# A change to a kernel

A Trainium2 kernel in Tile for eight cores. Each change is traced through the code before it is run; then its result is given, and at the end why.

## The inputs

From the reference program:

~~~python
kernel_name = 'mk_sandwich_d1_jaxref_r4_a4320f'
~~~

The reference program's inputs, by name, type and shape, before any split over the cores:

~~~text
L0_attn_x: bfloat16 [4, 1024, 256]
L0_attn_c_attn_w: bfloat16 [768, 256]
L0_attn_c_attn_b: bfloat16 [768]
L0_attn_q2l_w: bfloat16 [32, 16]
L0_attn_q2l_b: bfloat16 [32]
L0_attn_kv2l_w: bfloat16 [32, 16]
L0_attn_kv2l_b: bfloat16 [32]
L0_attn_l2o_w: bfloat16 [16, 32]
L0_attn_l2o_b: bfloat16 [16]
L0_attn_wqk_w: bfloat16 [32, 32]
L0_attn_wqk_b: bfloat16 [32]
L0_attn_cproj_w: bfloat16 [256, 256]
L0_attn_cproj_b: bfloat16 [256]
L0_ffn_w_qkv: bfloat16 [256, 768]
L0_ffn_w_o: bfloat16 [256, 256]
L0_ffn_g1: bfloat16 [256]
L0_ffn_b1: bfloat16 [256]
L0_ffn_wg: bfloat16 [256, 8]
L0_ffn_w1: bfloat16 [8, 256, 1024]
L0_ffn_bb1: bfloat16 [8, 1024]
L0_ffn_w2: bfloat16 [8, 1024, 256]
L0_ffn_bb2: bfloat16 [8, 256]
L0_ffn_g2: bfloat16 [256]
L0_ffn_b2: bfloat16 [256]
~~~

## The kernel

This version passes the check below.

~~~python
import contextlib
import ml_dtypes
import numpy as np
import concourse.bass as bass
from concourse import mybir
from concourse.kernels.custom_comms.operand import DstId, remote_transfer
from concourse.libnrt import PhysicalAddress, get_dma_mask_from_physical, logical_to_physical_core_id
BF = mybir.dt.bfloat16
F32 = mybir.dt.float32
ACT = mybir.ActivationFunctionType
ALU = mybir.AluOpType
I32 = mybir.dt.int32
AX = mybir.AxisListType
P = 128
NEG = -1.0e30
RC_MIN, RC_MAX = 1.0e-33, 1.0e30
SHIFTS = (-30.0, 0.0)
def input_shard_spec():
    return {"L0_attn_x": (("core_a", "core_b"), None, None)}
def _consts():
    bf = ml_dtypes.bfloat16
    cols, names, off = [], {}, 0
    def add(name, a):
        nonlocal off
        full = np.zeros((P, a.shape[1]), np.float32)
        full[: a.shape[0]] = a
        names[name] = (off, a.shape[0], a.shape[1])
        off += a.shape[1]
        cols.append(full)
    i = np.arange(P)
    add("ident", np.eye(P))
    add("i32rep", np.tile(np.eye(32), (1, 8)))
    isl = np.zeros((32, P))
    isl[:, 0:32] = np.eye(32)
    isl[:, 64:96] = np.eye(32)
    add("islot", isl)
    add("bm32", np.kron(np.eye(8), np.ones((16, 32))))
    for p in range(2):
        wm = np.zeros((P, P))
        ks = np.zeros((P, P))
        for s in range(2):
            h = 2 * p + s
            wm[32 * h : 32 * h + 32, 64 * s : 64 * s + 64] = 1.0
            ks[32 * h : 32 * h + 32, 64 * s : 64 * s + 32] = np.eye(32)
        add(f"wm{p}", wm)
        add(f"ks{p}", ks)
    ncrit = off
    mqk = np.where(i[None, :] <= i[:, None], 0.0, NEG)
    add("mask", mqk)
    add("ones", np.ones((P, P)))
    add("i16rep", np.tile(np.eye(16), (1, 8)))
    add("bm16", np.kron(np.eye(8), np.ones((16, 16))))
    cb = np.concatenate(cols, 1).astype(bf)
    L, T = 32, 1024
    inv = (1.0 / 10000.0 ** (np.arange(0, L, 2, dtype=np.float32) / np.float32(L))).astype(np.float32)
    fr = np.outer(np.arange(T, dtype=np.float32), inv).astype(np.float32)
    cos = np.repeat(np.cos(fr), 2, -1).T
    sin = np.repeat(np.sin(fr), 2, -1).T
    rot = np.zeros((32, 32))
    for a in range(16):
        rot[2 * a, 2 * a + 1] = -1.0
        rot[2 * a + 1, 2 * a] = 1.0
    rotT = np.kron(np.eye(4), rot.T)
    kb = np.zeros((P, 1))
    kb[32] = kb[96] = 1.0
    c4, s4 = np.tile(cos, (4, 1)), np.tile(sin, (4, 1))
    cf = np.concatenate([rotT, kb, c4[:, :512], s4[:, :512], c4[:, 512:], s4[:, 512:]], 1).astype(np.float32)
    return cb, names, ncrit, cf
def _phys(logical, node):
    return logical_to_physical_core_id(logical, node, trn_type="TRN2")
def kernel(tc, ins, outs):
    nc = tc.nc
    out = outs[0]
    cb_np, cnames, ncrit, cf_np = _consts()
    cb_d = nc.inline_tensor(cb_np, name="const_bf")
    cf_d = nc.inline_tensor(cf_np, name="const_f32")
    pid = nc.partition_id()
    hh = pid % 2
    V, S, G, PE = nc.vector, nc.scalar, nc.gpsimd, nc.tensor
    mm = PE.matmul
    with contextlib.ExitStack() as st:
        cp = st.enter_context(tc.tile_pool(name="cp", bufs=1))
        wp = st.enter_context(tc.tile_pool(name="wp", bufs=2))
        ptp = st.enter_context(tc.tile_pool(name="ptp", bufs=2))
        ps_d = st.enter_context(tc.tile_pool(name="ps_d", bufs=2, space=bass.MemoryType.PSUM))
        ps_m = st.enter_context(tc.tile_pool(name="ps_m", bufs=3, space=bass.MemoryType.PSUM))
        ps_o = st.enter_context(tc.tile_pool(name="ps_o", bufs=1, space=bass.MemoryType.PSUM))
        def psm(shape, dt=F32, name="m"):
            return ps_m.tile(shape, dt, tag="m", name=name)
        def psd(shape, dt=F32, name="d"):
            return ps_d.tile(shape, dt, tag="d", name=name)
        pss = psm
        turn = [0]
        def psr(shape, dt=F32, name="s"):
            turn[0] += 1
            return (psd if turn[0] % 5 > 2 else psm)(shape, dt, name)
        def load(shape, src, dt=BF, eng=None, name=None):
            t = cp.tile(shape, dt, name=name)
            (eng or nc.sync).dma_start(out=t[:], in_=src)
            return t
        col = lambda n: ins["L0_attn_" + n].rearrange("(n o) -> n o", o=1)
        xr = ins["L0_attn_x"][0].rearrange("(t p) c -> p t c", p=P)
        cb = cp.tile([P, cb_np.shape[1]], BF, name="cb")
        nc.sync.dma_start(out=cb[:, 0:ncrit], in_=cb_d[:, 0:ncrit])
        q2l = load([32, 16], ins["L0_attn_q2l_w"][:, :], name="q2l", eng=nc.scalar)
        kv2l = load([32, 16], ins["L0_attn_kv2l_w"][:, :], name="kv2l", eng=nc.scalar)
        x_sb = cp.tile([P, 8, 256], BF, name="x_sb")
        nc.sync.dma_start(out=x_sb[:, 0:4, :], in_=xr[:, 0:4, :])
        wqk = load([32, 32], ins["L0_attn_wqk_w"][:, :], name="wqk", eng=nc.scalar)
        C = {k: cb[0:r, o : o + n] for k, (o, r, n) in cnames.items()}
        caw = ins["L0_attn_c_attn_w"].rearrange("(j n) c -> n j c", j=3)
        wn = cp.tile([P, 3, 256], BF, name="wn")
        nc.sync.dma_start(out=wn[:], in_=caw[bass.ds(hh * 128, 128), :, :])
        cf = cp.tile([P, cf_np.shape[1]], F32, tag="late", name="cf")
        bqkv = cp.tile([P, 3], BF, name="bqkv")
        cab = ins["L0_attn_c_attn_b"].rearrange("(j n) -> n j", j=3)
        nc.scalar.dma_start(out=bqkv[:], in_=cab[bass.ds(hh * 128, 128), :])
        lb = cp.tile([32, 4], BF, name="lb")
        for j, n in enumerate(("q2l_b", "kv2l_b", "wqk_b")):
            nc.scalar.dma_start(out=lb[:, j : j + 1], in_=col(n))
        nc.sync.dma_start(out=cf[:, 0:129], in_=cf_d[:, 0:129])
        nc.sync.dma_start(out=cf[:, 129:1153], in_=cf_d[:, 129:1153])
        l2o = load([16, 32], ins["L0_attn_l2o_w"][:, :], name="l2o", eng=nc.scalar)
        nc.scalar.dma_start(out=lb[0:16, 3:4], in_=col("l2o_b"))
        nc.sync.dma_start(out=x_sb[:, 4:8, :], in_=xr[:, 4:8, :])
        nc.sync.dma_start(out=cb[:, ncrit:], in_=cb_d[:, ncrit:])
        nc.sync.dma_start(out=cf[:, 1153:2177], in_=cf_d[:, 1153:2177])
        tabs = [(cf[:, 129:641], cf[:, 641:1153]), (cf[:, 1153:1665], cf[:, 1665:2177])]
        rotT, kb1 = cf[:, 0:128], cf[:, 128:129]
        cpw = cp.tile([P, 2, 2, 128], BF, name="cpw")
        cproj = ins["L0_attn_cproj_w"].rearrange("(o p) c -> p o c", p=P)
        nc.sync.dma_start(out=cpw[:, :, 0, :], in_=cproj[:, :, bass.ds(hh * 128, 128)])
        nc.sync.dma_start(out=cpw[:, :, 1, :], in_=cproj[:, :, bass.ds((1 - hh) * 128, 128)])
        row = lambda n: ins["L0_" + n].rearrange("(o n) -> o n", o=1).to_broadcast([P, 256])
        vecs = cp.tile([P, 4, 256], BF, name="vecs")
        cpb = cp.tile([1, 512], BF, name="cpb")
        for j in range(2):
            nc.sync.dma_start(out=cpb[:, 256 * j : 256 * j + 256], in_=ins["L0_attn_cproj_b"].rearrange("(o n) -> o n", o=1))
        wqkv = ins["L0_ffn_w_qkv"].rearrange("(k p) (j n) -> p k j n", p=P, j=3)
        w2n = cp.tile([P, 2, 3, 128], BF, name="w2n")
        for k in range(2):
            nc.sync.dma_start(out=w2n[:, k], in_=wqkv[:, k, :, bass.ds(hh * 128, 128)])
        wo = cp.tile([P, 2, 256], BF, name="wo")
        nc.sync.dma_start(out=wo[:, 0, :], in_=ins["L0_ffn_w_o"][bass.ds(hh * 128, 128), :])
        nc.sync.dma_start(out=wo[:, 1, :], in_=ins["L0_ffn_w_o"][bass.ds((1 - hh) * 128, 128), :])
        for j, n in enumerate(("g1", "b1", "g2", "b2")):
            nc.sync.dma_start(out=vecs[:, j, :], in_=row("ffn_" + n))
        wg = load([P, 2, 8], ins["L0_ffn_wg"].rearrange("(k p) e -> p k e", p=P), name="wg")
        bb1n = load([64, 128], ins["L0_ffn_bb1"].rearrange("e (f p) -> (e f) p", p=P), name="bb1n")
        bb2 = load([8, 256], ins["L0_ffn_bb2"][:, :], name="bb2")
        w1 = cp.tile([P, 8, 2, 1024], BF, name="w1")
        w2 = cp.tile([P, 8, 8, 256], BF, name="w2")
        for e in range(8):
            nc.sync.dma_start(out=w1[:, e], in_=ins["L0_ffn_w1"][e].rearrange("(k p) f -> p k f", p=P))
            nc.sync.dma_start(out=w2[:, e], in_=ins["L0_ffn_w2"][e].rearrange("(k p) n -> p k n", p=P))
        nhalf = cp.tile([P, 8], F32, name="nhalf")
        G.memset(nhalf[:], -0.5)
        wqkT2 = cp.tile([32, 2, 64], BF, name="wqkT2")
        G.memset(wqkT2[:], 0.0)
        yo1 = [cp.tile([P, 512], BF, name=f"yo1_{c}") for c in range(2)]
        yo2 = [cp.tile([P, 256], BF, name=f"yo2_{c}") for c in range(2)]
        gath = nc.dram_tensor("gath", [2, 4, 512, 256], BF)
        tcc = st.enter_context(
            tc.collective(
                replica_groups=[list(range(8))],
                shared_outs=[t[:] for t in (*yo1, *yo2)] + [gath[:, :, :, :]],
                sems=6,
            )
        )
        sems = tcc.sems
        def arms(fn):
            for arm in tc.SwitchCoreId([mybir.EngineType.Pool], n=256):
                fn(arm, arm.logical % 8)
        def send(arm, rank_to, sem, src, dst):
            tgt = _phys(arm.logical - arm.logical % 8 + rank_to, arm.node_id_4)
            mask = get_dma_mask_from_physical(arm.pa.phys, tgt)
            pa = PhysicalAddress.from_phys(tgt)
            tcc.remote_dma_fused(
                [
                    remote_transfer(
                        dst_ids=[DstId(rid=pa.rid, pnc=pa.pnc)],
                        dma_engine_mask=mask,
                        remote_sem=sem.sem,
                        src=src,
                        dst=dst,
                    )
                ]
            )
            return bin(mask).count("1")
        def ln_stats(src_list, pool=False):
            n = len(src_list)
            mv = wp.tile([P, 4, 2], F32, tag="mv", bufs=4, name="mv")
            rs = wp.tile([P, 4], F32, tag="rs", bufs=4, name="rs")
            for i, s in enumerate(src_list):
                bs = wp.tile([P, 6], F32, tag="bs", bufs=4, name="bs")
                V.bn_stats(out=bs[:], in_=s)
                V.bn_aggr(out=mv[:, i, :], in_=bs[:])
            if pool:
                G.tensor_scalar(out=rs[:, 0:n], in0=mv[:, 0:n, 1], scalar1=1e-5, scalar2=None, op0=ALU.add)
                G.tensor_tensor(out=rs[:, 0:n], in0=rs[:, 0:n], in1=nhalf[:, 0:n], op=ALU.pow)
                return mv, rs
            v = wp.tile([P, 4], F32, tag="nv", name="nv")
            u = wp.tile([P, 4], I32, tag="nu", name="nu")
            w = wp.tile([P, 4], F32, tag="nw", name="nw")
            V.tensor_scalar(out=v[:, 0:n], in0=mv[:, 0:n, 1], scalar1=1e-5, scalar2=None, op0=ALU.add)
            V.tensor_scalar(out=u[:, 0:n], in0=v[:, 0:n].bitcast(I32), scalar1=1, scalar2=None, op0=ALU.logical_shift_right)
            V.tensor_scalar(out=w[:, 0:n], in0=mv[:, 0:n, 1], scalar1=1e-5, scalar2=-0.5, op0=ALU.add, op1=ALU.mult)
            V.tensor_scalar(out=rs[:, 0:n].bitcast(I32), in0=u[:, 0:n], scalar1=-1, scalar2=0x5F3759DF, op0=ALU.mult, op1=ALU.add)
            r, v, w = rs[:, 0:n], v[:, 0:n], w[:, 0:n]
            for _ in range(2):
                V.tensor_tensor(out=v, in0=r, in1=r, op=ALU.mult)
                V.tensor_tensor(out=v, in0=v, in1=w, op=ALU.mult)
                V.scalar_tensor_tensor(out=r, in0=v, scalar=1.5, in1=r, op0=ALU.add, op1=ALU.mult)
            return mv, rs
        def norm(dst, src, mv, rs, i, eng=None):
            (eng or V).tensor_scalar(out=dst, in0=src, scalar1=mv[:, i, 0:1], scalar2=rs[:, i : i + 1], op0=ALU.subtract, op1=ALU.mult)
        def trans4(dst, srcs, ps=None):
            t = (ps or psr)([P, 512], BF)
            for i, s in enumerate(srcs):
                PE.transpose(t[:, i * 128 : i * 128 + 128], s, C["ident"])
            V.tensor_copy(out=dst, in_=t[:, 0 : 128 * len(srcs)])
        xnTs = []
        def norm1_stats(c):
            return ln_stats([x_sb[:, 4 * c + i, :] for i in range(4)], pool=c == 0)
        def norm1(c, stats=None):
            mv, rs = stats or norm1_stats(c)
            xn = wp.tile([P, 4, 256], BF, tag="xn", name="xn")
            for i in range(4):
                norm(xn[:, i, :], x_sb[:, 4 * c + i, :], mv, rs, i)
            xnT = wp.tile([P, 2, 512], BF, tag="xT", name="xnT")
            for k in range(2):
                trans4(xnT[:, k, :], [xn[:, i, k * 128 : k * 128 + 128] for i in range(4)])
            xnTs.append(xnT)
        def transpose_to(dst, src, r, n):
            t = psr([P, P], BF)
            PE.transpose(t[0:n, 0:r], src, C["ident"][0:r, 0:r])
            V.tensor_copy(out=dst, in_=t[0:n, 0:r])
        def rep(src, r, n, k):
            t = cp.tile([r, k, n], BF, name=nc.make_name("rep", add_next_id=True))
            V.tensor_copy(out=t[:], in_=src.unsqueeze(1).to_broadcast([r, k, n]))
            return t
        def blk(lhs, rhs, mask, n, name):
            t = psr([P, 256])
            mm(t[:, 0:n], lhs, rhs, start=True, stop=True)
            o = cp.tile([P, n], BF, name=name)
            V.tensor_tensor(out=o[:], in0=t[:, 0:n], in1=mask, op=ALU.mult)
            return o
        wall = cp.tile([P, 4, 2, 256], BF, tag="wall", name="wall")
        def comb(j, b, n, name):
            o = wall[:, 2 * j] if n == 256 else cp.tile([P, 2, n], BF, name=name)
            r = wall[:, 2 * j + 1] if n == 256 else None
            t = psr([P, 2, 256])
            for k in range(2):
                mm(t[:, k, 0:n], wn[:, j, k * 128 : k * 128 + 128], b[:], start=True, stop=True)
            V.tensor_copy(out=o if n == 256 else o[:], in_=t[:, :, 0:n])
            if r is not None:
                tv = t[:].rearrange("p k (a two) -> p (k a) two", two=2)
                rv = r.rearrange("p k (a two) -> p (k a) two", two=2)
                S.mul(out=rv[:, :, 0], in_=tv[:, :, 1], mul=-1.0)
                S.copy(out=rv[:, :, 1], in_=tv[:, :, 0])
            return o, r
        f2 = lambda t: t[:].rearrange("p a b -> p (a b)")
        q1 = [cp.tile([P, 8, 512], BF, tag=f"q{c}", name=f"q1_{c}") for c in range(2)]
        def clear(c):
            for b in range(2):
                G.memset(q1[c][64 * b : 64 * b + 64, 1 - b : 8 : 2, :], 0.0)
        ka1 = cp.tile([P, 4, 1024], BF, name="ka1")
        va1 = cp.tile([P, 8, 8, 17], BF, name="va1")
        q2 = {}
        k2 = {}
        va2 = cp.tile([P, 8, 8, 17], BF, name="va2")
        def qk1(c, m):
            cs = slice(c * 512, c * 512 + 512)
            xnT = xnTs[c]
            for qk, (wa, wb) in enumerate(((wqT, wqTr), (wkT, wkTr))):
                ts = []
                for w, tab, bias in ((wa, tabs[c][0], ba), (wb, tabs[c][1], bb)):
                    t = psm([P, 512], name="pj")
                    for k in range(2):
                        mm(t[:], w[:, k, m * 128 : m * 128 + 128], xnT[:, k, :], start=(k == 0), stop=(k == 1))
                    tt = wp.tile([P, 512], BF, tag="rt", bufs=3, name="rt")
                    j = 2 * qk + m
                    V.scalar_tensor_tensor(out=tt[:], in0=t[:], scalar=bias[:, j : j + 1], in1=tab, op0=ALU.add, op1=ALU.mult)
                    ts.append(tt)
                if c == 0:
                    t = psd([P, 2, 512], name="pj2")
                for p in range(2):
                    w = wsp[p][:] if qk == 0 else C[f"ks{p}"]
                    o = psm([P, 512], name="pj2") if c else t[:, p, :]
                    mm(o[:] if c else o, w, ts[0][:], start=True, stop=False)
                    mm(o[:] if c else o, w, ts[1][:], start=False, stop=True)
                    if c and qk:
                        V.tensor_scalar(out=ka1[:, 2 * m + p, cs], in0=o[:], scalar1=kb1, scalar2=None, op0=ALU.add)
                    elif c:
                        for e in range(2):
                            r = slice(64 * e, 64 * e + 64)
                            V.tensor_scalar(out=q1[c][r, 4 * m + 2 * p + e, :], in0=o[r, :], scalar1=qb[r, :], scalar2=None, op0=ALU.add)
                if c:
                    continue
                if qk:
                    S.activation(out=ka1[:, 2 * m : 2 * m + 2, cs], in_=t[:], func=ACT.Identity, bias=kb1)
                else:
                    for e in range(2):
                        r = slice(64 * e, 64 * e + 64)
                        S.activation(out=q1[c][r, 4 * m + e : 4 * m + 4 : 2, :], in_=t[r], func=ACT.Identity, bias=qb[r, :])
        def v1(c):
            t = psr([P, 4, 128], name="v1")
            for i in range(4):
                for k in range(2):
                    mm(t[:, i, :], xnTs[c][:, k, i * 128 : i * 128 + 128], wvT[:, k, :], start=(k == 0), stop=(k == 1))
            V.tensor_tensor(
                out=va1[:, 4 * c : 4 * c + 4, :, 0:16],
                in0=t[:].rearrange("p i (h d) -> p i h d", d=16),
                in1=bvb[:].rearrange("p (h d) -> p h d", d=16).unsqueeze(1).to_broadcast([P, 4, 8, 16]),
                op=ALU.add,
            )
        class Attn:
            def __init__(self, q, k, va, scale, bias, shift):
                self.q, self.k, self.va, self.scale = q, k, va, scale
                self.shift = shift
                self.bias = bias
                self.yr = {}
                self.bad = {}
            def maxima(self, c, p0, nh=4):
                ng = c + 1
                for h2 in range(0, nh, 2):
                    mx = wp.tile([P, 4, 2, 2], F32, tag="mx", name="mx")
                    for i in range(4):
                        for g in range(ng):
                            n = min(512, (4 * c + i + 1) * 128 - 512 * g)
                            tl = []
                            for e in range(2):
                                j = h2 + e
                                t = pss([P, 512], name="sr")
                                tl.append(t)
                                mm(t[:, 0:n], self.q(c, p0, j, 0)[:, i * 128 : i * 128 + 128], self.k(p0, j, 0)[:, g * 512 : g * 512 + n], start=True, stop=True, skip_group_check=True)
                            for e, t in enumerate(tl):
                                if g == c:
                                    V.tensor_tensor(out=t[:, n - 128 : n], in0=t[:, n - 128 : n], in1=C["mask"], op=ALU.add)
                                V.tensor_reduce(out=mx[:, i, e, g : g + 1], in_=t[:, 0:n], axis=AX.X, op=ALU.max)
                            yield
                    nm = wp.tile([P, 4, 2], BF, tag="nm", name="nm")
                    V.tensor_reduce(out=nm[:], in_=mx[:, :, :, 0:ng], axis=AX.X, op=ALU.max, negate=True)
                    t = pss([2, 512], BF, name="nmT")
                    for i in range(4):
                        PE.transpose(t[:, i * 128 : i * 128 + 128], nm[:, i, :], C["ident"])
                    mr = wp.tile([2, 512], BF, tag="mr", name="mr")
                    V.tensor_copy(out=mr[:], in_=t[:])
                    for e in range(2):
                        nc.sync.dma_start(out=self.shift(c, p0, h2 + e), in_=mr[e : e + 1, :])
            def probs(self, c, p0, nh=4, check=True):
                va = self.va
                if c not in self.yr:
                    self.yr[c] = wp.tile([P, 4, 128], BF, tag="yr", name="yr")
                yr = self.yr[c]
                nf = 4 * c
                W = nf * 512 + 1280
                doff = [nf * 512 + o for o in (0, 512, 896, 1152)]
                po = ps_o.tile([P, 4, nh, 17], F32, tag="o", name="po")
                for h2 in range(0, nh, 2):
                    pt = ptp.tile([P, 2, 4 * 512 + 1280], BF, tag="pt", name="pt")
                    off = 0
                    groups = [[(kb, 0)] for kb in range(nf)] + [[(nf, 0)], [(nf + 1, 128)], [(nf + 2, 256), (nf + 3, 384)]]
                    for grp in groups:
                        ts = psd([P, 2, 512], name="st")
                        w = 0
                        for kb, q0 in grp:
                            n = 512 - q0
                            for e in range(2):
                                mm(
                                    ts[:, e, w : w + n],
                                    self.k(p0, h2 + e, 1)[:, kb * 128 : kb * 128 + 128],
                                    self.q(c, p0, h2 + e, 1)[:, q0:512],
                                    start=True,
                                    stop=True,
                                    skip_group_check=True,
                                )
                            w += n
                        S.activation(out=pt[:, :, off : off + w], in_=ts[:, :, 0:w], func=ACT.Exp, scale=self.scale, bias=self.bias)
                        off += w
                        yield
                    for j in range(4):
                        d = pt[:, :, doff[j] : doff[j] + 128]
                        G.affine_select(out=d, in_=d, pattern=[[0, 2], [1, 128]], compare_op=ALU.is_ge, fill=0.0, base=0, channel_multiplier=-1)
                    for e in range(2):
                        for i in range(4):
                            for kb in range(nf + i + 1):
                                o = kb * 512 + i * 128 if kb < nf else doff[kb - nf] + (i - (kb - nf)) * 128
                                mm(po[:, i, h2 + e, :], pt[:, e, o : o + 128], at(va[:, kb], 2 * p0 + h2 + e), start=(kb == 0), stop=(kb == nf + i))
                rc = wp.tile([P, 4, nh], F32, tag="rc", name="rc")
                V.reciprocal(out=rc[:], in_=po[:, :, :, 16])
                if check:
                    bad = self.bad[c, p0] = wp.tile([P, 4 * nh], BF, tag="bad", bufs=4, name="bad")
                    b1 = wp.tile([P, 4 * nh], BF, tag="bad1", name="bad1")
                    r = rc[:].rearrange("p i h -> p (i h)")
                    V.tensor_scalar(out=b1[:], in0=r, scalar1=RC_MIN, scalar2=None, op0=ALU.is_lt)
                    V.scalar_tensor_tensor(out=bad[:], in0=r, scalar=RC_MAX, in1=b1[:], op0=ALU.is_gt, op1=ALU.add)
                V.tensor_tensor(
                    out=yr[:, :, bass.ds(p0 * 32, 16 * nh)].rearrange("p i (h d) -> p i h d", d=16),
                    in0=po[:, :, :, 0:16],
                    in1=rc[:].unsqueeze(3).to_broadcast([P, 4, nh, 16]),
                    op=ALU.mult,
                )
        shc = cp.tile([P, 2], F32, name="shc")
        for j in range(2):
            G.memset(shc[:, j : j + 1], SHIFTS[j])
        def at(ap, i):
            return ap[:, i, :] if isinstance(i, int) else ap[:, bass.ds(i, 1), :].rearrange("p o n -> p (o n)")
        def shift1(c, p0, j):
            b = 64 * (j % 2) + 32
            return at(q1[c][b : b + 1], 2 * p0 + j)
        rows2 = lambda j, e: slice(32 * j, 32 * j + 16 + e)
        A1 = Attn(
            lambda c, p0, j, e: at(q1[c], 2 * p0 + j), lambda p0, j, e: at(ka1, p0 + j // 2), va1,
            float(32.0**-0.5), shc[:, 0:1], shift1,
        )
        A2 = Attn(
            lambda c, p0, j, e: q2[c][rows2(j, e), p0 // 2, :], lambda p0, j, e: k2[0][rows2(j, e), p0 // 2, :], va2,
            0.25, shc[:, 1:2], None,
        )
        def staged2(c, p0):
            n = 512 * (c + 1)
            hg = bass.ds(p0 // 2, 1)
            qs = wp.tile([64, 512], BF, tag="qs", bufs=1, name="qs")
            ks = wp.tile([64, 1024], BF, tag="ks", bufs=1, name="ks")
            def copy(rows):
                V.tensor_copy(out=qs[:].unsqueeze(1), in_=q2[c][rows, hg, :])
                V.tensor_copy(out=ks[:, 0:n].unsqueeze(1), in_=k2[0][rows, hg, 0:n])
            with tc.If(p0 % 2 == 0) as low:
                copy(slice(0, 64))
            with low.Else():
                copy(slice(64, 128))
            a = Attn(
                lambda c, p0, j, e: qs[rows2(j, e), :], lambda p0, j, e: ks[rows2(j, e), :], va2,
                0.25, shc[:, 1:2], lambda c, p0, j: qs[32 * j + 16 : 32 * j + 17, :],
            )
            a.yr = A2.yr
            return a
        x1o = cp.tile([P, 2, 2, 256], F32, name="x1o")
        late = {}
        M = {}
        def mid_send(c):
            yr = A1.yr[c]
            yT = wp.tile([P, 512], BF, tag="yT", name="yT")
            trans4(yT[:], [yr[:, i, :] for i in range(4)], psm)
            zs = []
            for i2 in range(2):
                t = (pss if c else psm)([P, 2, 256], name="z")
                mm(t[:].rearrange("p i n -> p (i n)"), C["ones"][0:1, :], cpb[:], start=True, stop=True, skip_group_check=True)
                zs.append(t)
            cnt = []
            arms(lambda arm, r: cnt.append(send(arm, r ^ 1, sems[c], yT[:], yo1[c][:])))
            tcc.wait_inc(sems[c], cnt[0], acquire=[yo1[c][:]])
            M[c] = (zs, yT)
        def norm4(c, dst, src, mv, rs):
            for i in range(4):
                norm(dst[:, i, :], src[i], mv, rs, i)
        def mid_ln(c):
            zt, yT = M[c]
            x1 = wp.tile([P, 4, 256], F32, tag="x1", bufs=1, name="x1")
            xb = wp.tile([P, 4, 256], BF, tag="xn", name="xb")
            zs = []
            for i in range(4):
                z = zt[i // 2][:, i % 2, :]
                j = slice(i * 128, i * 128 + 128)
                mm(z, yT[:, j], cpT[:, 0, :], start=False, stop=True, skip_group_check=True)
                mm(z, yo1[c][:, j], cpT[:, 1, :], start=False, stop=True, skip_group_check=True)
                zs.append(z)
            mv, rs = ln_stats(zs, pool=True)
            for i in (1, 3, 0, 2):
                norm(x1[:, i, :], zs[i], mv, rs, i)
                (G if i % 2 else V).tensor_tensor(out=x1[:, i, :], in0=x1[:, i, :], in1=x_sb[:, 4 * c + i, :], op=ALU.add)
            x1s = [x1[:, i, :] for i in range(4)]
            mv, rs = ln_stats(x1s, pool=True)
            norm4(c, xb, x1s, mv, rs)
            nc.sync.dma_start(out=x1o[:, c], in_=x1[:, bass.ds(hh * 2, 2), :])
            M[c] = xb
        def mid_qk(c):
            cs = slice(c * 512, c * 512 + 512)
            xb = M[c]
            xT = wp.tile([P, 2, 512], BF, tag="xT", name="xT")
            for k in range(2):
                trans4(xT[:, k, :], [xb[:, i, k * 128 : k * 128 + 128] for i in range(4)], psm)
            q2[c] = cp.tile([P, 2, 512], BF, tag=f"q{c}", name=f"q2_{c}")
            if c == 0:
                k2[0] = cp.tile([P, 2, 1024], BF, tag="wall", name="ka2")
            for j, dst in ((0, q2[c][:]), (1, k2[0][:, :, cs])):
                for m in range(2):
                    t = (pss if c else psm)([P, 512], name="q2")
                    for k in range(2):
                        mm(t[:], w2s[:, k, j, 4 * m : 4 * m + 4, :].rearrange("p h d -> p (h d)"), xT[:, k, :], start=(k == 0), stop=(k == 1))
                    if j:
                        V.tensor_scalar(out=dst[:, m, :], in0=t[:], scalar1=kb2[:], scalar2=None, op0=ALU.add)
                    else:
                        S.copy(out=dst[:, m, :], in_=t[:])
            M[c] = xT
        def mid_v(c):
            xT = M[c]
            t = psm([P, 4, 128], name="v2")
            for i in range(4):
                for k in range(2):
                    mm(t[:, i, :], xT[:, k, i * 128 : i * 128 + 128], w2n[:, k, 2, :], start=(k == 0), stop=(k == 1))
            V.tensor_copy(out=va2[:, 4 * c : 4 * c + 4, :, 0:16], in_=t[:].rearrange("p i (h d) -> p i h d", d=16))
        def mid_hs(c):
            if c == 0:
                late["hs"] = cp.tile([P, 2, 2, 256], F32, tag="late", name="hs")
            mv, rs = ln_stats([x1o[:, c, i, :] for i in range(2)])
            for i in range(2):
                norm(late["hs"][:, c, i, :], x1o[:, c, i, :], mv, rs, i)
        flag = cp.tile([1, 4], mybir.dt.int32, name="flag")
        def verify(n, A, c):
            t = psm([1, 32], name="nb")
            o = 0
            for p0 in range(4):
                b = A.bad.get((c, p0))
                if b is not None:
                    n_ = b.shape[1]
                    mm(t[:, o : o + n_], C["ones"][:, 0:1], b[:], start=True, stop=True)
                    o += n_
            V.tensor_reduce(out=flag[:, n : n + 1], in_=t[:], axis=AX.X, op=ALU.max)
        def guard(n, A, c):
            v = nc.values_load(flag[0:1, n : n + 1], min_val=0, max_val=256)
            with tc.If(v > 0):
                with tc.For_i(0, 4) as p0:
                    a = A if A is A1 else staged2(c, p0)
                    run(a.maxima(c, p0, 2), a.probs(c, p0, 2, check=False))
        hT = cp.tile([P, 2, 512], BF, name="hT")
        wt = cp.tile([P, 4, 8], F32, name="wt")
        gates = {}
        def post(c):
            yr = A2.yr[c]
            hs = late["hs"]
            yT = wp.tile([P, 512], BF, tag="yT", name="yT")
            trans4(yT[:], [yr[:, i, :] for i in range(4)], psm)
            cnt = []
            def fn(arm, r):
                o = 256 * (1 - r % 2)
                cnt.append(send(arm, r ^ 1, sems[2 + c], yT[:, o : o + 256], yo2[c][:]))
            arms(fn)
            own = wp.tile([P, 256], BF, tag="own", name="own")
            nc.sync.dma_start(out=own[:], in_=yT[:, bass.ds(hh * 256, 256)])
            tcc.wait_inc(sems[2 + c], cnt[0], acquire=[yo2[c][:]])
            for i in range(2):
                t = psm([P, 512], name="o")
                mm(t[:, 0:256], own[:, i * 128 : i * 128 + 128], wo[:, 0, :], start=True, stop=False)
                mm(t[:, 0:256], yo2[c][:, i * 128 : i * 128 + 128], wo[:, 1, :], start=False, stop=True)
                V.tensor_tensor(out=hs[:, c, i, :], in0=t[:, 0:256], in1=hs[:, c, i, :], op=ALU.add)
            mv, rs = ln_stats([hs[:, c, i, :] for i in range(2)], pool=(c == 1))
            lg = wp.tile([P, 2, 8], F32, tag="lg", name="lg")
            em = wp.tile([P, 2, 8], F32, tag="em", name="em")
            gates[c] = (lg, em)
            for i in range(2):
                h = hs[:, c, i, :]
                V.scalar_tensor_tensor(out=h, in0=h, scalar=mv[:, i, 0:1], in1=vecs[:, 0, :], op0=ALU.subtract, op1=ALU.mult)
                V.scalar_tensor_tensor(out=h, in0=h, scalar=rs[:, i : i + 1], in1=vecs[:, 1, :], op0=ALU.mult, op1=ALU.add)
                hb = wp.tile([P, 2, 256], BF, tag="hb", name="hb")
                V.tensor_copy(out=hb[:, 0, :], in_=h)
                V.tensor_tensor(out=hb[:, 1, :], in0=h, in1=hb[:, 0, :], op=ALU.subtract)
                q = (2 * c + i) * 128
                t = psm([P, 2, 2, 128], BF)
                for a in range(2):
                    for k in range(2):
                        PE.transpose(t[:, a, k, :], hb[:, a, k * 128 : k * 128 + 128], C["ident"])
                V.tensor_copy(out=hT[:, :, q : q + 128], in_=t[:, 0])
                hl = wp.tile([P, 2, 128], BF, tag="hl", name="hl")
                V.tensor_copy(out=hl[:], in_=t[:, 1])
                t = psm([P, 8])
                for k in range(2):
                    mm(t[:], hT[:, k, q : q + 128], wg[:, k, :], start=(k == 0), stop=False)
                for k in range(2):
                    mm(t[:], hl[:, k, :], wg[:, k, :], start=False, stop=(k == 1))
                V.tensor_copy(out=lg[:, i, :], in_=t[:])
                m8 = wp.tile([P, 8], F32, tag="m8", name="m8")
                V.max(out=m8[:], in_=lg[:, i, :])
                nm1 = wp.tile([P, 1], F32, tag="nm1", name="nm1")
                V.tensor_scalar(out=nm1[:], in0=m8[:, 0:1], scalar1=m8[:, 1:2], scalar2=-0.5, op0=ALU.add, op1=ALU.mult)
                V.tensor_scalar(out=em[:, i, :], in0=lg[:, i, :], scalar1=m8[:, 1:2], scalar2=0.5, op0=ALU.is_ge, op1=ALU.mult)
                V.tensor_scalar(out=lg[:, i, :], in0=lg[:, i, :], scalar1=nm1[:], scalar2=None, op0=ALU.add)
        def gate(c):
            hs = late["hs"]
            lg, em = gates[c]
            e = wp.tile([P, 2, 8], F32, tag="e", name="e")
            S.activation(out=e[:], in_=lg[:], func=ACT.Tanh)
            V.scalar_tensor_tensor(out=wt[:, 2 * c : 2 * c + 2, :], in0=e[:], scalar=1.0, in1=em[:], op0=ALU.add, op1=ALU.mult)
            for i in range(2):
                h = hs[:, c, i, :]
                w_ = wt[:, 2 * c + i, :]
                wb = wp.tile([P, 8], BF, tag="wb", name="wb")
                V.tensor_copy(out=wb[:], in_=w_)
                t = pss([8, P], BF)
                PE.transpose(t[:], wb[:], C["ident"])
                wT = wp.tile([8, P], BF, tag="wT", name="wT")
                V.tensor_copy(out=wT[:], in_=t[:])
                t = pss([P, 256])
                mm(t[:], wT[:], bb2[:], start=True, stop=True)
                V.tensor_tensor(out=h, in0=t[:], in1=h, op=ALU.add)
        def steps(g, n):
            for _ in range(n):
                next(g, None)
        def run(*gens):
            for g in gens:
                for _ in g:
                    pass
        def merge(a, b, na, nb):
            live = [(a, na), (b, nb)]
            while live:
                for g, n in list(live):
                    for _ in range(n):
                        if next(g, live) is live:
                            live.remove((g, n))
                            break
        def chain(*gens):
            for g in gens:
                yield from g
        def once(*fns):
            for fn in fns:
                fn()
                yield
        with tc.manual_schedule(engines={mybir.EngineType.PE, mybir.EngineType.DVE, mybir.EngineType.Pool}):
            clear(0)
            rq = rep(q2l[:], 32, 16, 8)
            rk = rep(kv2l[:], 32, 16, 8)
            bq = blk(f2(rq), C["i32rep"], C["bm32"], 256, "bq")
            stats = norm1_stats(0)
            clear(1)
            bk = blk(f2(rk), C["i32rep"], C["bm32"], 256, "bk")
            wqT, wqTr = comb(0, bq, 256, "wqT")
            wkT, wkTr = comb(1, bk, 256, "wkT")
            norm1(0, stats)
            wqkT = cp.tile([32, 32], BF, name="wqkT")
            transpose_to(wqkT[:], wqk[:], 32, 32)
            V.tensor_copy(out=wqkT2[:, :, 0:32], in_=wqkT[:].unsqueeze(1).to_broadcast([32, 2, 32]))
            ba = cp.tile([P, 4], F32, name="ba")
            bb = cp.tile([P, 4], F32, name="bb")
            t = psr([P, 8])
            for qk, b in enumerate((bq, bk)):
                for m in range(2):
                    j = 2 * qk + m
                    mm(t[:, j : j + 1], b[:, m * 128 : m * 128 + 128], bqkv[:, qk : qk + 1], start=True, stop=False)
                    mm(t[:, j : j + 1], C["i32rep"][:, 0:128], lb[:, qk : qk + 1], start=False, stop=True)
            V.tensor_copy(out=ba[:], in_=t[:, 0:4])
            t = psr([P, 8])
            mm(t[:, 0:4], rotT, ba[:], start=True, stop=True)
            V.tensor_copy(out=bb[:], in_=t[:, 0:4])
            wsp = [blk(C["i32rep"][:, 0:128], f2(wqkT2), C[f"wm{p}"], 128, f"wsp{p}") for p in range(2)]
            qb = cp.tile([P, 1], F32, name="qb")
            t = psr([P, 8])
            mm(t[:, 0:1], C["islot"], lb[:, 2:3], start=True, stop=True)
            V.tensor_copy(out=qb[:], in_=t[:, 0:1])
            qk1(0, 0)
            stats = norm1_stats(1)
        g = A1.probs(0, 0)
        steps(g, 2)
        l2oT = cp.tile([32, 16], BF, name="l2oT")
        transpose_to(l2oT[:], l2o[:], 16, 32)
        rlo = rep(l2oT[:], 32, 16, 8)
        bv = blk(f2(rk), f2(rlo), C["bm16"], 128, "bv")
        wvT, _ = comb(2, bv, 128, "wvT")
        bvrow = cp.tile([1, 128], BF, name="bvrow")
        t = psr([P, P])
        mm(t[0:1, :], bqkv[:, 2:3], bv[:], start=True, stop=False)
        mm(t[0:1, :], lb[:, 1:2], f2(rlo), start=False, stop=False)
        mm(t[0:1, :], lb[0:16, 3:4], C["i16rep"], start=False, stop=True)
        V.tensor_copy(out=bvrow[:], in_=t[0:1, :])
        t = psr([P, P])
        mm(t[:], C["ones"][0:1, :], bvrow[:], start=True, stop=True)
        bvb = cp.tile([P, 128], F32, name="bvb")
        V.tensor_copy(out=bvb[:], in_=t[:])
        G.memset(va1[:, :, :, 16], 1.0)
        v1(0)
        norm1(1, stats)
        qk1(0, 1)
        run(g)
        qk1(1, 0)
        v1(1)
        run(A1.probs(0, 2))
        verify(0, A1, 0)
        g = A1.probs(1, 0)
        steps(g, 3)
        qk1(1, 1)
        run(g)
        w2s = cp.tile([P, 2, 2, 8, 32], BF, name="w2s")
        G.memset(w2s[:], 0.0)
        G.memset(va2[:, :, :, 16], 1.0)
        for j in range(2):
            tc.keep_in_program_order(V.tensor_copy(out=w2s[:, :, j, :, 0:16], in_=w2n[:, :, j, :].rearrange("p k (h d) -> p k h d", d=16)))
        kb2 = cp.tile([P, 1], F32, name="kb2")
        kbi = cp.tile([P, 4], F32, name="kbi")
        G.iota(kbi[:], pattern=[[-32, 4]], base=-16, channel_multiplier=1, allow_small_or_imprecise_dtypes=True)
        V.tensor_scalar(out=kbi[:], in0=kbi[:], scalar1=0.0, scalar2=None, op0=ALU.is_equal)
        V.tensor_reduce(out=kb2[:], in_=kbi[:], axis=AX.X, op=ALU.add)
        cpT = cp.tile([P, 2, 256], BF, name="cpT")
        for k in range(2):
            trans4(cpT[:, k, :], [cpw[:, o, k, :] for o in range(2)])
        bb1 = cp.tile([P, 8, 8], BF, name="bb1")
        transpose_to(bb1[:].rearrange("p e f -> p (e f)"), bb1n[:], 64, 128)
        res = cp.tile([P, 2, 2, 256], BF, tag="wall", name="res")
        H1 = {}
        def up(c, e):
            h1 = H1[c, e] = wp.tile([P, 8, 256], BF, tag="h1", bufs=3, name="h1")
            for f4 in range(0, 8, 4):
                t = psd([P, 4, 256], name="e1")
                for f in range(4):
                    for k in range(2):
                        mm(t[:, f, :], w1[:, e, k, (f4 + f) * 128 : (f4 + f) * 128 + 128], hT[:, k, c * 256 : c * 256 + 256], start=(k == 0), stop=(k == 1))
                for f in range(4):
                    S.activation(out=h1[:, f4 + f, :], in_=t[:, f, :], func=ACT.Gelu_apprx_tanh, bias=bb1[:, e, f4 + f : f4 + f + 1])
        def down(c, e, ps=None):
            acc = late["hs"][:, c]
            h1 = H1.pop((c, e))
            te = (ps or pss)([P, 2, 256], name="e2")
            for i in range(2):
                t = te[:, i, :]
                for f in range(8):
                    mm(t, h1[:, f, i * 128 : i * 128 + 128], w2[:, e, f, :], start=(f == 0), stop=(f == 7))
                V.scalar_tensor_tensor(out=acc[:, i, :], in0=t, scalar=wt[:, 2 * c + i, e : e + 1], in1=acc[:, i, :], op0=ALU.mult, op1=ALU.add)
        def moe(c, experts):
            for e in experts:
                up(c, e)
                down(c, e)
        cnt = {}
        def tail(c):
            for i in range(2):
                a = late["hs"][:, c, i, :]
                mv, rs = ln_stats([a], pool=True)
                V.scalar_tensor_tensor(out=a, in0=a, scalar=mv[:, 0, 0:1], in1=vecs[:, 2, :], op0=ALU.subtract, op1=ALU.mult)
                V.scalar_tensor_tensor(out=a, in0=a, scalar=rs[:, 0:1], in1=vecs[:, 3, :], op0=ALU.mult, op1=ALU.add)
                mv, rs = ln_stats([a], pool=True)
                V.tensor_scalar(out=a, in0=a, scalar1=mv[:, 0, 0:1], scalar2=None, op0=ALU.subtract)
                V.scalar_tensor_tensor(out=res[:, c, i, :], in0=a, scalar=rs[:, 0:1], in1=x1o[:, c, i, :], op0=ALU.mult, op1=ALU.add)
            def fin(arm, r):
                dst = gath[c, r // 2, (r % 2) * 256 : (r % 2) * 256 + 256, :].rearrange("(t p) n -> p t n", p=P)
                cnt[r] = send(arm, 0, sems[4 + c], res[:, c], dst)
            arms(fin)
        def store(c):
            with tc.If(pid == 0):
                tcc.wait_inc(sems[4 + c], sum(cnt.values()), acquire=[gath[c]])
                for b in range(4):
                    nc.sync.dma_start(
                        out=out[b, c * 512 : c * 512 + 512, :].rearrange("(p x) n -> p (x n)", p=P),
                        in_=gath[c, b].rearrange("(p x) n -> p (x n)", p=P),
                    )
        guard(0, A1, 0)
        mid_send(0)
        g = A1.probs(1, 2)
        steps(g, 2)
        mid_ln(0)
        steps(g, 5)
        mid_qk(0)
        mid_v(0)
        run(g)
        verify(1, A1, 1)
        mid_hs(0)
        guard(1, A1, 1)
        mid_send(1)
        g = A2.probs(0, 0)
        steps(g, 2)
        mid_ln(1)
        run(g)
        run(A2.probs(0, 2))
        verify(2, A2, 0)
        mid_qk(1)
        mid_v(1)
        guard(2, A2, 0)
        mid_hs(1)
        with tc.manual_schedule(engines={mybir.EngineType.Activation}):
            run(A2.probs(1, 0))
            post(0)
            run(A2.probs(1, 2))
            verify(3, A2, 1)
            gate(0)
            up(0, 0)
            down(0, 0)
        guard(3, A2, 1)
        with tc.manual_schedule(engines={mybir.EngineType.Activation}):
            post(1)
            moe(0, range(1, 8))
            gate(1)
            moe(1, range(8))
        tail(0)
        store(0)
        tail(1)
        store(1)
~~~

## The check

Each version is built for the chip and then run in the instruction-level simulator with its race detector on. The run must end, and the outputs must be finite and agree with the reference within bounds. A version can fail by a data race, a semaphore race, a deadlock, NaN or inf, wrong values, a read of memory that it has not written, or a refusal by the build. The simulator fills memory that was never written with NaN and refuses most reads of bytes that still belong to an earlier tile. Tile gives a tile its slot at its first write; tiles of one tag take their slots in the order in which the code first writes them, while other ready work may be reordered; a deadlock over slots is found when the kernel is built. The race detector takes semaphore waits and drains, with what follows from them, as order. Queue order serves between TensorE's matmuls and transposes, except in the row-tile case below; on another engine it does not order a compute instruction's write after an earlier compute instruction's read, whatever the distance. It also counts as data races, when nothing orders them, two engines on one PSUM bank and 32-partition quadrant, reads included; two matmuls from different row tiles of one tiling mode into one bank and quadrant; and two Pool instructions in which different Q7 cores both read or both write the same 16 partitions, the cores being counted from each operand's start partition. A wait on an engine's compute instruction covers its earlier compute instructions. Most reads of SBUF or PSUM bytes last written under another tensor's name are refused, padding included.

## Change 1, to the kernel above

~~~diff
--- before.py
+++ after.py
@@ -221,7 +221,7 @@
             V.tensor_copy(out=dst, in_=t[:, 0 : 128 * len(srcs)])
         xnTs = []
         def norm1_stats(c):
-            return ln_stats([x_sb[:, 4 * c + i, :] for i in range(4)], pool=c == 0)
+            return ln_stats([x_sb[:, 4 * c + i, :] for i in range(4)], pool=True)
         def norm1(c, stats=None):
             mv, rs = stats or norm1_stats(c)
             xn = wp.tile([P, 4, 256], BF, tag="xn", name="xn")
@@ -650,7 +650,8 @@
             qk1(0, 0)
             stats = norm1_stats(1)
         g = A1.probs(0, 0)
-        steps(g, 2)
+        steps(g, 5)
+        qk1(0, 1)
         l2oT = cp.tile([32, 16], BF, name="l2oT")
         transpose_to(l2oT[:], l2o[:], 16, 32)
         rlo = rep(l2oT[:], 32, 16, 8)
@@ -668,9 +669,8 @@
         V.tensor_copy(out=bvb[:], in_=t[:])
         G.memset(va1[:, :, :, 16], 1.0)
         v1(0)
+        run(g)
         norm1(1, stats)
-        qk1(0, 1)
-        run(g)
         qk1(1, 0)
         v1(1)
         run(A1.probs(0, 2))
~~~

### Trace

1. Hunk by hunk.
 - `norm1_stats`: `pool=c == 0` becomes `pool=True`. For c=1 the inverse square root moves to Pool: tags `mv`, `rs`, constant `nhalf`. Tags `nv`, `nu`, `nw` lose one user.
 - After `g = A1.probs(0, 0)`: `steps(g, 2)` becomes `steps(g, 5)`, followed by `qk1(0, 1)`. Touches PSUM tags `d`, `m`, `o`; SBUF `pt`, `q1[0]`, `ka1`, `va1`.
 - After `v1(0)`: `run(g)` moves ahead of `norm1(1, stats)`, and the old `qk1(0, 1)` and `run(g)` are removed.

2. Pool path for c=1. `G.tensor_scalar(out=rs[:, 0:n], in0=mv[:, 0:n, 1], ...)` has n=4; `mv` is [P,4,2] and `rs` is [P,4], both SBUF and so reachable by GpSimd. `nhalf` is [P,8], filled by `G.memset(nhalf[:], -0.5)` long before. `mv` and `rs` have `bufs=4`; at this point only the c=0 and c=1 pairs exist. Could the two Pool instructions clash across cores? All operands start at partition 0, so core k touches 16k to 16k+15 in both; each core reads back what it wrote itself, and Tile supplies the waits with DVE. This closes.

3. Where the generator stops. For c=0, `nf = 4 * c` is 0, so `groups` is `[[(0,0)], [(1,128)], [(2,256),(3,384)]]`: three yields per `h2`, with `h2` = 0 and 2. W = 1280, `doff` = 0, 512, 896, 1152.
 - next 1: `ts` from tag `d`, w=512, Exp into `pt[:, :, 0:512]`, yield.
 - next 2: w=384, Exp to 512:896, yield. The old code stopped here.
 - next 3: w=256+128=384, Exp to 896:1280, yield.
 - next 4: resumes after the inner loop. It emits four `G.affine_select` and then the PV loop for `h2`=0, then the first score group of `h2`=2, yield.
 - next 5: second score group of `h2`=2, yield.

4. Does the score part for `h2`=2 have its inputs? It needs `at(q1[0], 2)` and `at(q1[0], 3)`, and `at(ka1, 1)`. `qk1(0, 0)` with m=0 writes `q1[0][r, e:4:2, :]`, heads 0 to 3, and `ka1[:, 0:2, 0:512]`; `clear(0)` zeroed the other halves. Present and ordered.

5. Does the PV loop have its inputs? The fourth `next` emits `mm(po[:, i, h2 + e, :], pt[:, e, o : o + 128], at(va[:, kb], 2 * p0 + h2 + e), ...)`. First trip: e=0, i=0, kb=0 reads `va1[:, 0, 0, :]`, 17 columns. Middle trip: e=0, i=2, kb=1 reads `va1[:, 1, 0, :]`. Last: e=1, i=3, kb=3 reads `va1[:, 3, 1, :]`. Who has written `va1` by then? Its writers are `G.memset(va1[:, :, :, 16], 1.0)` and the `V.tensor_tensor(out=va1[:, 4 * c : 4 * c + 4, :, 0:16], ...)` inside `v1`. Both come after `steps(g, 5)` in the text: the memset is just above `v1(0)`, and `v1(0)` needs `wvT` and `bvb`, which are themselves built after it.

6. Could reordering rescue it? Tile takes dependencies from the order of the code. A read placed before the write makes the write wait on the read (write after read), never the reverse. `va1` comes from `cp` with `bufs=1` and no earlier writer, so at these matmuls it does not even have a slot from a first write. All 20 PV matmuls of `h2`=0 read bytes nothing produced, on every schedule.

7. The moved `qk1(0, 1)`. It uses `xnTs[0]`, `wsp`, `qb`, `ba`, `bb`, all written in the manual block. It writes `q1[0]` heads 4 to 7 and `ka1[:, 2:4, 0:512]`, disjoint from what `g` reads. Its two `psd` tiles follow the generator's `d` tiles, whose Exp readers have already been emitted, so two slots rotate. `po` holds the single `o` slot until `g` ends; `qk1` does not use `o`. No cycle.

8. `norm1(1, stats)` after `run(g)`: its result `xnTs[1]` is first read by `qk1(1, 0)`, still later. `xn` and `xT` have two slots each. Closed.

9. Weighing. The remaining moves look sound; the early PV loop is certain. It would be met as an unwritten read of `va1`; were the bytes merely consumed, the NaN fill would enter `po` and `yr`, a later stage of the same fault. A builder refusal of a slotless tile is the other possible form. The forecast is a read of memory never written.

Verdict before the run: it reads memory that it has not written, or goes out of bounds (chance of passing: 2 in 100).

### Result

The version read memory that it had not written, or went out of bounds.

~~~text
concourse.bass_interp.WorkerFailure: Worker process crashed during simulation: 1 (exit code 1), 2 (exit code 1), 3 (exit code 1), 4 (exit code 1), 5 (exit code 1), 6 (exit code 1), 7 (exit code 1), 8 (exit code 1)
Worker 1 raised RuntimeError: Attempt to read data for sbuf tensor va1_202 (id: 36) accessed memory that's uninitialized
(The other workers' errors are in this exception's `raised`, and on stderr.)
~~~

## Trying a fix

Step 5 of the trace found it: the message's `va1_202` is `va1`, read by the PV matmuls that `steps(g, 5)` emits before its memset and `v1(0)`. Three steps stop at the last score group, before those matmuls, and keep the moved `qk1(0, 1)` where it is.

~~~diff
--- before.py
+++ after.py
@@ -651,5 +651,5 @@
             stats = norm1_stats(1)
         g = A1.probs(0, 0)
-        steps(g, 5)
+        steps(g, 3)
         qk1(0, 1)
         l2oT = cp.tile([32, 16], BF, name="l2oT")
~~~

The third yield follows the last Exp of `h2`=0, so selects and PV matmuls come in `run(g)`, after both writers of `va1`. The two `d` slots already have their Exp readers when `qk1(0, 1)` takes them, and `po` is first written later. `mv` and `rs` keep four slots for two pairs. A hidden slot cycle or a race on the Pool path for c=1 remains possible but unlikely, since c=0 already runs that path. Chance of passing: 91 in 100.

The patched version passed the check.

The pass confirms that stopping at the third yield puts every read of `va1` after its writers, and that the Pool path for c=1 and both moves hold together; none was tested alone, and the patched version was not run on a chip. The patch cures the fault. It gives up two of the three added steps: the first two score groups of `h2`=2 again come after `v1(0)`.

## Why change 1 failed

Tile takes dependencies from the order of the code, so a read placed before the first write of its buffer stays before it; the check states that never-written memory is NaN. Before the change, `steps(g, 2)` stopped short of the PV matmuls of `h2`=0, and `run(g)`, which emitted them, stood after `v1(0)`; `steps(g, 5)` emitted them before both writers of `va1`. A chip would be harmed too: the matmuls would take whatever SBUF held, and those values would enter `po` and then `yr`.

The trace in hindsight. The forecast was right, by the right cause. Step 5 decided it, resting on step 3's count of three yields per `h2`; both hold.

Step 6's count holds: for each e, i = 0 to 3 takes 1+2+3+4 = 10 matmuls, and two e give 20. Step 7's claim about the `psd` tiles holds as well: `qk1(0, 1)` takes one per `qk`, so two.

The result settles step 9's doubt between an unwritten read and a builder refusal: the kernel was built and the simulator refused the read. The patched version keeps the pool change of step 2, the moved `qk1(0, 1)` and the moved `run(g)`, and it passed, which agrees with steps 2, 7 and 8.

To carry over. When a generator is advanced further before its inputs are built, count its yields and list what the code between the last old yield and the new one reads; each such buffer needs its writer earlier in the code.
